# A change to a kernel

A Trainium2 kernel in Tile for eight cores. Each change is traced through the code before it is run; then its result is given, and at the end why.

## The inputs

From the reference program:

~~~python
kernel_name = 'mk_seq_postln_d1_jaxref_r4_feef26'
_drawn_inputs = setup_float32
def setup_float32(seed: int=0):
    np.random.seed(seed)
    _w = jnp.asarray
    def _L0_attn_setup():
        import jax, jax.numpy as jnp
        import numpy as np
        B, N, C = (8, 1024, 256)
        key = jax.random.key(0)
        k1, k2, k3 = jax.random.split(key, 3)
        x = jax.random.normal(k1, (B, N, C), dtype=jnp.float32)
        w_qkv = jax.random.normal(k2, (3 * C, C), dtype=jnp.float32) * C ** (-0.5)
        w_conv1 = jax.random.normal(k3, (C,), dtype=jnp.float32) * C ** (-0.5)
        return {'x': x, 'w_qkv': w_qkv, 'w_conv1': w_conv1}
    _L0_attn_in = _L0_attn_setup()
    def _L0_ffn_setup():
        import jax, jax.numpy as jnp
        import numpy as np
        D = 256
        H = 192
        E = 8
        K = 2
        NS = 2
        ROUTE_SCALE = 1.0
        def _gated_mlp(x, w1, w2):
            h = x @ w1.T
            y, g = jnp.split(h, 2, axis=-1)
            return y * jax.nn.silu(g) @ w2.T
        key = jax.random.key(0)
        ks = jax.random.split(key, 6)
        s = 0.02
        return {'x': jax.random.normal(ks[0], (2, 256, D), jnp.float32), 'gate_w': jax.random.normal(ks[1], (E, D), jnp.float32) * s, 'W1': jax.random.normal(ks[2], (E, 2 * H, D), jnp.float32) * s, 'W2': jax.random.normal(ks[3], (E, D, H), jnp.float32) * s, 'Ws1': jax.random.normal(ks[4], (2 * NS * H, D), jnp.float32) * s, 'Ws2': jax.random.normal(ks[5], (D, NS * H), jnp.float32) * s}
    _L0_ffn_in = _L0_ffn_setup()
    _d = {'L0_attn_x': _L0_attn_in['x'], 'L0_attn_w_qkv': _L0_attn_in['w_qkv'], 'L0_attn_w_conv1': _L0_attn_in['w_conv1'], 'L0_ffn_gate_w': _L0_ffn_in['gate_w'], 'L0_ffn_W1': _L0_ffn_in['W1'], 'L0_ffn_W2': _L0_ffn_in['W2'], 'L0_ffn_Ws1': _L0_ffn_in['Ws1'], 'L0_ffn_Ws2': _L0_ffn_in['Ws2']}
    _x0 = _d['L0_attn_x']
    _d['L0_attn_x'] = jax.random.normal(jax.random.fold_in(jax.random.key(0), 1), (2, 2048, 256), dtype=_x0.dtype)
    del _x0
    return _d
def setup_float32(seed=0):
    import zlib
    import numpy as np
    out = dict(_drawn_inputs(seed))
    spreads = {}
    factors = {'L0_ffn_gate_w': 8.0,
     'L0_ffn_W1': 8.0,
     'L0_ffn_W2': 8.0,
     'L0_ffn_Ws1': 2.875,
     'L0_ffn_Ws2': 2.794}
    for name, (base, spread) in spreads.items():
        noise = np.random.default_rng([zlib.crc32(name.encode()), seed]).standard_normal(out[name].shape)
        drawn = base * np.exp(spread * noise) if base else spread * noise
        out[name] = jnp.asarray(drawn.astype(out[name].dtype))
    for name, factor in factors.items():
        out[name] = (out[name] * factor).astype(out[name].dtype)
    return out
def setup_inputs():
    return {k: jnp.asarray(v).astype(jnp.bfloat16) for k, v in setup_float32(0).items()}
~~~

## The kernel

This version passes the check below.

~~~python
import ml_dtypes
import numpy as np
import concourse.tile as tile
from concourse import mybir
import concourse.bass as bass
import concourse.bass_isa as bass_isa
from concourse.replica_groups import get_cc_xor_peer_info
F32 = mybir.dt.float32
BF = mybir.dt.bfloat16
AF = mybir.ActivationFunctionType
ALU = mybir.AluOpType
AX = mybir.AxisListType
def input_shard_spec():
    return {
        "L0_attn_x": ("core_a", ("core_b", "hbm"), None),
        "L0_ffn_W1": (("core_a", "core_b"), None, "hbm"),
        "L0_ffn_W2": (("core_a", "core_b"), "hbm", None),
    }
def kernel(tc, ins, outs):
    nc = tc.nc
    x = ins["L0_attn_x"][:, :, :]
    wqkv = ins["L0_attn_w_qkv"][:, :]
    wc1 = ins["L0_attn_w_conv1"][:]
    gw = ins["L0_ffn_gate_w"]
    W1 = ins["L0_ffn_W1"]
    W2 = ins["L0_ffn_W2"]
    Ws1 = ins["L0_ffn_Ws1"][:, :]
    Ws2 = ins["L0_ffn_Ws2"][:, :]
    out = outs[0][:, :, :]
    NB = -1.0e30
    EPS = 1e-5
    tblnp = np.zeros((8, 128, 16), np.float32)
    for c in range(8):
        for q in range(8):
            own = (q // 4) == (c // 4)
            tblnp[c, :, q] = 0.0 if own else NB
            tblnp[c, :, 8 + q] = 1.0 if own else 0.0
    tbl_d = nc.inline_tensor(tblnp, name="own_sel_table")
    id_d = nc.inline_tensor(np.eye(128).astype(ml_dtypes.bfloat16), name="own_ident")
    from contextlib import ExitStack
    es = ExitStack()
    with es:
        cst = es.enter_context(tc.tile_pool(name="cst", bufs=1))
        wkl = es.enter_context(tc.tile_pool(name="wkl", bufs=12))
        dr = es.enter_context(tc.tile_pool(name="dr", bufs=1, space=bass.MemoryType.DRAM))
        wk = es.enter_context(tc.tile_pool(name="wk", bufs=4))
        pbig = es.enter_context(tc.tile_pool(name="pbig", bufs=4, space=bass.MemoryType.PSUM))
        pz = es.enter_context(tc.tile_pool(name="pz", bufs=1, space=bass.MemoryType.PSUM))
        psm = es.enter_context(tc.tile_pool(name="psm", bufs=2, space=bass.MemoryType.PSUM))
        ident = cst.tile([128, 128], BF, name="ident")
        cw = cst.tile([128, 2], BF, name="cw")
        x_sb = cst.tile([128, 4, 256], BF, name="x_sb")
        wq = cst.tile([128, 6, 256], BF, name="wq")
        wqv = wqkv.rearrange("(k p) d -> p k d", p=128)
        xv = x.flatten().rearrange("(p i d) -> p i d", p=128, i=4)
        nc.sync.dma_start(out=wq[:, 0:2, :], in_=wqkv[0:256, :].rearrange("(p k) d -> p k d", k=2))
        nc.scalar.dma_start(out=cw[:], in_=wc1.rearrange("(p k) -> p k", k=2))
        nc.sync.dma_start(out=x_sb[:, 0:2, :], in_=xv[:, 0:2, :])
        nc.sync.dma_start(out=x_sb[:, 2:4, :], in_=xv[:, 2:4, :])
        nc.sync.dma_start(out=ident[:], in_=id_d[:, :])
        nc.sync.dma_start(out=wq[:, 2:4, :], in_=wqv[:, 2:4, :])
        ws1n = cst.tile([128, 2, 768], BF, name="ws1n")
        w1n = cst.tile([128, 2, 384], BF, name="w1n")
        for e in range(2):
            nc.sync.dma_start(out=w1n[64 * e:64 * e + 64, :, :], in_=W1[e, :, :].rearrange("(s p j) d -> p s (j d)", s=2, p=64))
        nc.sync.dma_start(out=ws1n[:], in_=Ws1.rearrange("(s p j) d -> p s (j d)", s=2, p=128))
        spid = nc.sync.partition_id()
        tbl = cst.tile([128, 16], F32, name="tbl")
        nc.sync.dma_start(out=tbl[:], in_=tbl_d[:, :, :][bass.ds(spid, 1), :, :].rearrange("o r f -> (o r) f"))
        nc.sync.dma_start(out=wq[:, 4:6, :], in_=wqv[:, 4:6, :])
        gwn = cst.tile([128, 256], BF, name="gwn")
        nc.vector.memset(gwn[:], 0.0)
        nc.sync.dma_start(out=gwn[0:8, :], in_=gw[:, :])
        w2n = cst.tile([128, 2, 192], BF, name="w2n")
        ws2n = cst.tile([128, 2, 384], BF, name="ws2n")
        nc.scalar.preload_act_table_set("natural_log_exp_and_others")
        recv1 = cst.tile([128, 8, 2], F32, name="recv1")
        w1all = cst.tile([128, 8, 768], BF, name="w1all")
        w2all = cst.tile([128, 8, 384], BF, name="w2all")
        recvm = cst.tile([128, 8, 1], F32, name="recvm")
        recva = cst.tile([128, 8, 3], F32, name="recva")
        every = [cst.tile([128, 8, 256], BF, name="every%d" % i) for i in range(4)]
        cc = es.enter_context(tc.collective(
            replica_groups=[list(range(8))],
            shared_outs=[recv1[:], recvm[:], recva[:], w1all[:], w2all[:]] + [e[:] for e in every], sems=10))
        ET = mybir.EngineType
        es.enter_context(tc.manual_schedule(engines={ET.PE, ET.Activation, ET.DVE, ET.Pool}))
        ones = cst.tile([128, 512], BF, name="ones")
        nc.vector.memset(ones[:], 1.0)
        wd = cst.tile([128, 4, 128], BF, name="wd")
        nc.vector.memset(wd[:], 0.0)
        nhalf = cst.tile([128, 1], F32, name="nhalf")
        nc.vector.memset(nhalf[:], -0.5)
        om = cst.tile([128, 128], BF, name="om")
        nc.vector.memset(om[:], -1.0 / 256.0)
        dum = cst.tile([128, 1], F32, name="dum")
        nc.gpsimd.partition_all_reduce(dum[:], nhalf[:], 128, bass_isa.ReduceOp.max)
        warm = pz.tile([128, 512], F32, name="z1")
        for n in (512, 512, 512, 256):
            nc.tensor.matmul(warm[:, 0:n], lhsT=ones[:, 0:128], rhs=ones[:, 0:n], start=True, stop=True)
        def evac(dst, src, eng):
            if eng == "v":
                nc.vector.tensor_copy(dst, src)
            else:
                nc.scalar.copy(dst, src)
        def transposes(dst, blocks, eng):
            n = len(blocks)
            pt = pbig.tile([128, n, 128], BF, name="big")
            for i, b in enumerate(blocks):
                nc.tensor.transpose(pt[:, i, :b.shape[0]], b, ident[:b.shape[0], :b.shape[0]])
            evac(dst, pt[:], eng)
        xT = cst.tile([128, 2, 512], BF, name="xT")
        xcT = cst.tile([128, 2, 512], BF, name="xcT")
        wkT = cst.tile([128, 2, 2, 128], BF, name="wkT")
        wvT = cst.tile([128, 2, 2, 128], BF, name="wvT")
        gwT = cst.tile([128, 2, 8], BF, name="gwT")
        gwf = cst.tile([128, 2, 8], F32, name="gwf")
        gwc = cst.tile([128, 2, 2, 8], BF, name="gwc")
        ws1T = cst.tile([128, 2, 768], BF, name="ws1T")
        ws2T = cst.tile([128, 2, 384], BF, name="ws2T")
        w1m = cst.tile([128, 768], BF, name="w1m")
        w2m = cst.tile([128, 384], BF, name="w2m")
        def w1b(p, k, j, s):
            c = (3 * s + j) * 128
            return ws1T[:, k, c:c + 128] if p == 4 else w1all[:, 2 * p + k, c:c + 128]
        def w2b(p, j):
            c = 128 * j
            return ws2T[:, :, c:c + 128] if p == 4 else w2all[:, 2 * p:2 * p + 2, c:c + 128]
        yq = cst.tile([128, 15, 512], BF, name="yq")
        cy = cst.tile([128, 12], F32, name="cy")
        xs = cst.tile([128, 2, 512], BF, name="xs")
        order = [4, 0, 1, 2, 3]
        def u_wk(eng):
            transposes(wkT[:].rearrange("p a b c -> p (a b) c"),
                       [wq[:, 2 + kc, 128 * kd:128 * kd + 128] for kd in range(2) for kc in range(2)], eng)
        def u_ws1(s, eng):
            pt = pbig.tile([128, 2, 384], BF, name="big")
            for kd in range(2):
                for j in range(3):
                    nc.tensor.transpose(pt[:, kd, 128 * j:128 * j + 128], ws1n[:, s, 256 * j + 128 * kd:256 * j + 128 * kd + 128], ident[:])
            evac(ws1T[:, :, 384 * s:384 * s + 384], pt[:], eng)
        def u_ws2(eng):
            transposes(ws2T[:].rearrange("p k (j d) -> p (k j) d", j=3),
                       [ws2n[:, kd, :].rearrange("p (q j) -> p q j", j=3)[:, :, j] for kd in range(2) for j in range(3)], eng)
        def u_w1(s, eng):
            transposes(w1m[:, 384 * s:384 * s + 384].rearrange("p (b q) -> p b q", q=128),
                       [w1n[:, s, 128 * j:128 * j + 128] for j in range(3)], eng)
        def u_w2(eng):
            transposes(w2m[:].rearrange("p (j d) -> p j d", j=3),
                       [w2n[:].rearrange("p e (q j) -> p e q j", j=3)[:, :, :, j] for j in range(3)], eng)
        LATE = {12, 13, 14}
        BIAS = {10, 11}
        ypt = {}
        def u_ym(n, ks=(0, 1)):
            p, j = order[n // 3], n % 3
            if 0 in ks:
                ypt[n] = pz.tile([128, 512], F32, name="z1") if n == 11 else pbig.tile([128, 512], F32, name="big")
            for k in ks:
                nc.tensor.matmul(ypt[n][:], lhsT=w1b(p, k, j, 0), rhs=(xs if n in LATE else xcT)[:, k, :], start=(k == 0), stop=(k == 1))
        def u_ye(n, eng):
            yp = ypt[n]
            if n in BIAS:
                nc.scalar.activation(yq[:, n, :], yp[:], AF.Identity, bias=cy[:, n:n + 1], scale=1.0)
            else:
                evac(yq[:, n, :], yp[:], eng)
        def u_y(n, eng):
            u_ym(n)
            u_ye(n, eng)
        st1 = cst.tile([128, 4, 6], F32, name="st1")
        mv1 = cst.tile([128, 4, 2], F32, name="mv1")
        vxe = cst.tile([128, 4], F32, name="vxe")
        def u_xst(i):
            nc.vector.bn_stats(st1[:, i, :], x_sb[:, i, :])
        def u_xagg():
            for i in range(4):
                nc.vector.bn_aggr(mv1[:, i, :], st1[:, i, :])
            nc.vector.tensor_scalar(vxe[:].unsqueeze(2), mv1[:, :, 1:2], EPS, None, op0=ALU.add)
        gps = []
        def u_gwt():
            gps.append(pbig.tile([128, 2, 128], BF, name="big"))
            for k in range(2):
                nc.tensor.transpose(gps[0][:, k, :], gwn[:, 128 * k:128 * k + 128], ident[:])
        def u_gw():
            nc.vector.tensor_copy(gwT[:], gps[0][:, :, 0:8])
        xgp = []
        def u_gwc1():
            gm_ps = psm.tile([128, 8], F32, name="sm")
            xgp.append(gm_ps)
            for k in range(2):
                nc.tensor.matmul(gm_ps[:], lhsT=om[:], rhs=gwT[:, k, :], start=(k == 0), stop=(k == 1))
        def u_gwc2():
            nc.vector.tensor_tensor(out=gwf[:], in0=gwT[:], in1=xgp[0][:].unsqueeze(1).to_broadcast([128, 2, 8]), op=ALU.add)
            nc.vector.tensor_copy(gwc[:, 0, :, :], gwf[:])
            nc.vector.tensor_tensor(out=gwc[:, 1, :, :], in0=gwf[:], in1=gwc[:, 0, :, :], op=ALU.subtract)
        def u_xg():
            xg_ps = pz.tile([128, 4, 8], F32, name="z0")
            xgp.append(xg_ps)
            for i in range(4):
                for n, (k, h) in enumerate(kh):
                    nc.tensor.matmul(xg_ps[:, i, :], lhsT=xT[:, k, 128 * i:128 * i + 128], rhs=gwc[:, h, k, :],
                                     start=(i == 0 and n == 0), stop=False, skip_group_check=True)
        nwsb = cst.tile([128, 2], BF, name="nwsb")
        wvp = []
        def u_wv1():
            pt = pbig.tile([128, 2, 2, 128], BF, name="big")
            wvp.append(pt)
            for kd in range(2):
                for kc in range(2):
                    nc.tensor.transpose(pt[:, kd, kc, :], wq[:, 4 + kc, 128 * kd:128 * kd + 128], ident[:])
        def u_wv2():
            nc.scalar.copy(wvT[:], wvp[0][:])
        def u_wvm():
            nw_ps = psm.tile([128, 2], F32, name="sm")
            for kd in range(2):
                for kc in range(2):
                    nc.tensor.matmul(nw_ps[:, kd:kd + 1], lhsT=wq[:, 4 + kc, 128 * kd:128 * kd + 128], rhs=om[:, 0:1], start=(kc == 0), stop=(kc == 1))
            wvp.append(nw_ps)
        def u_wvm2():
            nc.vector.tensor_copy(nwsb[:], wvp[1][:])
        def u_xT(k, eng):
            transposes(xT[:, k, :].rearrange("p (b c) -> p b c", c=128), [x_sb[:, i, 128 * k:128 * k + 128] for i in range(4)], eng)
        kh = [(k, h) for k in range(2) for h in range(2)]
        def split(dst, src, scale=None):
            if scale is None:
                nc.vector.tensor_copy(dst[:, :, 0:1], src.unsqueeze(2))
                nc.vector.tensor_tensor(out=dst[:, :, 1:2], in0=src.unsqueeze(2), in1=dst[:, :, 0:1], op=ALU.subtract)
            else:
                nc.vector.tensor_scalar(dst[:, :, 0:1], src.unsqueeze(2), scale, None, op0=ALU.mult)
                nc.vector.scalar_tensor_tensor(out=dst[:, :, 1:2], in0=src.unsqueeze(2), scalar=scale, in1=dst[:, :, 0:1],
                                               op0=ALU.mult, op1=ALU.subtract)
        ub = psm.tile([128, 256], F32, name="sm")
        for k in range(2):
            nc.tensor.matmul(ub[:], lhsT=cw[:, k:k + 1].to_broadcast([128, 128]), rhs=wq[:, k, :], start=(k == 0), stop=(k == 1))
        agent = cst.tile([128, 4], F32, name="agent")
        scr = cst.tile([128, 4, 256], F32, name="scr")
        for i in range(4):
            nc.vector.tensor_tensor_reduce(out=scr[:, i, :], in0=x_sb[:, i, :], in1=ub[:], scale=1.0 / 16.0, scalar=0.0,
                                           op0=ALU.mult, op1=ALU.add, accum_out=agent[:, i:i + 1])
        u_xT(0, "a")
        u_xT(1, "a")
        u_wk("a")
        agb = cst.tile([128, 4, 2], BF, name="agb")
        split(agb, agent[:])
        scol_ps = psm.tile([128, 2], F32, name="sm")
        for k in range(2):
            for h in range(2):
                for i in range(4):
                    nc.tensor.matmul(scol_ps[:, k:k + 1], lhsT=x_sb[:, i, 128 * k:128 * k + 128], rhs=agb[:, i, h:h + 1],
                                     start=(i == 0 and h == 0), stop=(i == 3 and h == 1))
        u_xst(0)
        scol = cst.tile([128, 2, 2], BF, name="scol")
        split(scol, scol_ps[:])
        mn_ps = pz.tile([128, 512], F32, name="z1")
        for k in range(2):
            nc.tensor.matmul(mn_ps[:], lhsT=om[:], rhs=xT[:, k, :], start=(k == 0), stop=(k == 1))
        klp = psm.tile([128, 2], F32, name="sm")
        for c in range(2):
            for n, (k, h) in enumerate(kh):
                nc.tensor.matmul(klp[:, c:c + 1], lhsT=wkT[:, k, c, :], rhs=scol[:, k, h:h + 1], start=(n == 0), stop=(n == 3))
        kl_sb = cst.tile([128, 2], F32, name="kl_sb")
        nc.vector.tensor_copy(kl_sb[:], klp[:])
        inc1 = cc.remote_dma_broadcast_einops(recv1[:], kl_sb[:], remote_sem=cc.sems[0], repeat="R p f -> S p R f")
        cc.wait_inc(cc.sems[0], inc1, acquire=[recv1[:]])
        u_w1(0, "a")
        u_ws1(0, "a")
        u_wv1()
        u_wv2()
        u_w1(1, "a")
        def u_xc(k):
            nc.vector.tensor_tensor(out=xcT[:, k, :], in0=xT[:, k, :], in1=mn_ps[:], op=ALU.add)
        u_xc(0)
        def send_w1(g):
            sl = slice(384 * g, 384 * g + 384)
            incw = cc.remote_dma_broadcast_einops(w1all[:, :, sl], w1m[:, sl], remote_sem=cc.sems[(7, 9)[g]], repeat="R p f -> S p R f")
            cc.wait_inc(cc.sems[(7, 9)[g]], incw, acquire=[w1all[:, :, sl]])
        def send_w2():
            incw2 = cc.remote_dma_broadcast_einops(w2all[:], w2m[:], remote_sem=cc.sems[8], repeat="R p f -> S p R f")
            cc.wait_inc(cc.sems[8], incw2, acquire=[w2all[:]])
        send_w1(0)
        klw = cst.tile([128, 2, 8], F32, name="klw")
        nc.vector.tensor_tensor(out=klw[:], in0=recv1[:].rearrange("p r c -> p c r"),
                                in1=tbl[:, 8:16].unsqueeze(1).to_broadcast([128, 2, 8]), op=ALU.mult)
        klc = cst.tile([128, 2], F32, name="klc")
        nc.vector.tensor_reduce(out=klc[:].unsqueeze(2), in_=klw[:], axis=AX.X, op=ALU.add)
        km1 = cst.tile([128, 1], F32, name="km1")
        nc.vector.tensor_reduce(out=km1[:], in_=klc[:], axis=AX.X, op=ALU.max)
        nc.vector.memset(w2n[:, 0, 0:1], 0.0)
        nc.vector.memset(ws2n[:, 0, 0:1], 0.0)
        nc.sync.dma_start(out=w2n[:], in_=W2[:, :, :].rearrange("e p h -> p e h"))
        nc.sync.dma_start(out=ws2n[:], in_=Ws2.rearrange("(k p) h -> p k h", p=128))
        u_xc(1)
        kmx = cst.tile([128, 1], F32, name="kmx")
        nc.gpsimd.partition_all_reduce(kmx[:], km1[:], 128, bass_isa.ReduceOp.max)
        kld = cst.tile([128, 2], F32, name="kld")
        nc.vector.tensor_scalar(kld[:], klc[:], kmx[:], None, op0=ALU.subtract)
        kw = pz.tile([128, 512], F32, name="z0")
        nc.tensor.matmul(kw[:], lhsT=ones[:, 0:128], rhs=ones[:], start=True, stop=True)
        u_ym(0)
        ecol = cst.tile([128, 2], F32, name="ecol")
        nc.scalar.activation(ecol[:], kld[:], AF.Exp)
        ecb = cst.tile([128, 2, 2], BF, name="ecb")
        split(ecb, ecol[:])
        u_xst(1)
        u_gwt()
        u_ye(0, "a")
        u_gw()
        u_ym(1)
        b_ps = psm.tile([128, 3], F32, name="sm")
        for kd in range(2):
            for n, (k, h) in enumerate(kh):
                nc.tensor.matmul(b_ps[:, kd:kd + 1], lhsT=wq[:, 4 + k, 128 * kd:128 * kd + 128], rhs=ecb[:, k, h:h + 1], start=(n == 0), stop=(n == 3))
        for n, (k, h) in enumerate(kh):
            nc.tensor.matmul(b_ps[:, 2:3], lhsT=ones[:, 0:128], rhs=ecb[:, k, h:h + 1], start=(n == 0), stop=(n == 3))
        bb = cst.tile([128, 2, 2], BF, name="bb")
        split(bb, b_ps[:, 0:2])
        rin = cst.tile([128, 1], F32, name="rin")
        nc.vector.reciprocal(rin[:], b_ps[:, 2:3])
        u_xst(2)
        u_ye(1, "a")
        u_ws1(1, "a")
        l_ps = psm.tile([128, 4], F32, name="sm")
        for i in range(4):
            for n, (k, h) in enumerate(kh):
                nc.tensor.matmul(l_ps[:, i:i + 1], lhsT=xT[:, k, 128 * i:128 * i + 128], rhs=bb[:, k, h:h + 1], start=(n == 0), stop=(n == 3))
        lm = cst.tile([128, 1], F32, name="lm")
        nc.vector.tensor_reduce(out=lm[:], in_=l_ps[:], axis=AX.X, op=ALU.max)
        u_xst(3)
        gm = cst.tile([128, 1], F32, name="gm")
        nc.gpsimd.partition_all_reduce(gm[:], lm[:], 128, bass_isa.ReduceOp.max)
        nlm = cst.tile([128, 1], F32, name="nlm")
        nc.vector.tensor_scalar(nlm[:], gm[:], rin[:], -1.0, op0=ALU.mult, op1=ALU.mult)
        u_gwc1()
        u_gwc2()
        u_ym(2)
        u_ym(3)
        u_ym(4)
        u_ym(5)
        u_ye(2, "a")
        pf = cst.tile([128, 4], F32, name="pf")
        nc.scalar.activation(pf[:], l_ps[:], AF.Exp, bias=nlm[:], scale=rin[:])
        pc = cst.tile([128, 4, 2], BF, name="pc")
        split(pc, pf[:])
        u_xagg()
        incm = cc.remote_dma_broadcast_einops(recvm[:], nlm[:], remote_sem=cc.sems[1], repeat="R p f -> S p R f")
        cc.wait_inc(cc.sems[1], incm, acquire=[recvm[:]])
        u_ye(3, "a")
        u_ye(4, "a")
        u_w2("a")
        u_ye(5, "a")
        yps = psm.tile([128, 3, 2], F32, name="sm")
        for k in range(2):
            for i in range(4):
                nc.tensor.matmul(yps[:, k, :], lhsT=x_sb[:, i, 128 * k:128 * k + 128], rhs=pc[:, i, :], start=(i == 0), stop=(i == 3))
        for i in range(4):
            nc.tensor.matmul(yps[:, 2, :], lhsT=ones[:, 0:128], rhs=pc[:, i, :], start=(i == 0), stop=(i == 3))
        avs = cst.tile([128, 3], F32, name="avs")
        nc.vector.tensor_reduce(out=avs[:].unsqueeze(2), in_=yps[:], axis=AX.X, op=ALU.add)
        inca = cc.remote_dma_broadcast_einops(recva[:], avs[:], remote_sem=cc.sems[2], repeat="R p f -> S p R f")
        cc.wait_inc(cc.sems[2], inca, acquire=[recva[:]])
        send_w1(1)
        send_w2()
        mm = cst.tile([128, 8], F32, name="mm")
        nc.vector.scalar_tensor_tensor(out=mm[:], in0=recvm[:].rearrange("p r o -> p (r o)"), scalar=-1.0, in1=tbl[:, 0:8], op0=ALU.mult, op1=ALU.add)
        nM = cst.tile([128, 1], F32, name="nM")
        nc.vector.tensor_reduce(out=nM[:], in_=mm[:], axis=AX.X, op=ALU.max, negate=True)
        wall = cst.tile([128, 8], F32, name="wall")
        nc.scalar.activation(wall[:], mm[:], AF.Exp, bias=nM[:], scale=1.0)
        u_ws2("v")
        u_wvm()
        u_y(6, "a")
        u_xg()
        u_y(7, "a")
        ycw = cst.tile([128, 3, 8], F32, name="ycw")
        nc.vector.tensor_tensor(out=ycw[:], in0=recva[:].rearrange("p r c -> p c r"),
                                in1=wall[:].unsqueeze(1).to_broadcast([128, 3, 8]), op=ALU.mult)
        yc = cst.tile([128, 3], F32, name="yc")
        nc.vector.tensor_reduce(out=yc[:].unsqueeze(2), in_=ycw[:], axis=AX.X, op=ALU.add)
        u_wvm2()
        yb = cst.tile([128, 2, 2], BF, name="yb")
        split(yb, yc[:, 0:2])
        ac_ps = psm.tile([128, 2], F32, name="sm")
        for c in range(2):
            for n, (k, h) in enumerate(kh):
                nc.tensor.matmul(ac_ps[:, c:c + 1], lhsT=wvT[:, k, c, :], rhs=yb[:, k, h:h + 1], start=(n == 0), stop=False)
            for k in range(2):
                nc.tensor.matmul(ac_ps[:, c:c + 1], lhsT=nwsb[:, k:k + 1].to_broadcast([128, 128]), rhs=yb[:, k, 0:1], start=False, stop=(k == 1))
        avcb = cst.tile([128, 2, 2], BF, name="avcb")
        rtot = cst.tile([128, 1], F32, name="rtot")
        nc.vector.reciprocal(rtot[:], yc[:, 2:3])
        split(avcb, ac_ps[:], rtot[:])
        avcol = cst.tile([128, 2], F32, name="avcol")
        nc.vector.tensor_scalar(avcol[:], ac_ps[:], rtot[:], None, op0=ALU.mult)
        u_y(8, "a")
        q_ps = psm.tile([128, 20], F32, name="sm")
        for i in range(4):
            for k in range(2):
                nc.tensor.matmul(q_ps[:, i:i + 1], lhsT=xT[:, k, 128 * i:128 * i + 128], rhs=avcb[:, k, 0:1], start=(k == 0), stop=(k == 1))
        for k in range(2):
            nc.tensor.matmul(q_ps[:, 4:5], lhsT=avcb[:, k, 0:1].to_broadcast([128, 128]), rhs=avcb[:, k, 0:1], start=(k == 0), stop=(k == 1))
        var = cst.tile([128, 4], F32, name="var")
        nc.vector.scalar_tensor_tensor(out=var[:], in0=q_ps[:, 0:4], scalar=2.0 / 256.0, in1=vxe[:], op0=ALU.mult, op1=ALU.add)
        mva = cst.tile([128, 1], F32, name="mva")
        nc.vector.tensor_scalar(mva[:], q_ps[:, 4:5], 1.0 / 256.0, None, op0=ALU.mult)
        ev = cst.tile([128, 4], F32, name="ev")
        xga = xgp[1]
        for n, (k, h, g) in enumerate([(k, h, g) for k in range(2) for h, g in ((0, 0), (0, 1), (1, 0))]):
            nc.tensor.matmul(xga[:], lhsT=avcb[:, k, h:h + 1].to_broadcast([128, 128]),
                             rhs=gwc[:, g, k, :].unsqueeze(1).to_broadcast([128, 4, 8]), start=False, stop=(n == 5), skip_group_check=True)
        lnv = cst.tile([128, 4], F32, name="lnv")
        nc.scalar.activation(lnv[:], var[:], AF.Ln, bias=mva[:], scale=1.0)
        R = cst.tile([128, 4], F32, name="R")
        nc.scalar.activation(R[:], lnv[:], AF.Exp, scale=-0.5)
        m8 = cst.tile([128, 4, 8], F32, name="m8")
        df = cst.tile([128, 4, 8], F32, name="df")
        dfr = cst.tile([128, 4, 8], F32, name="dfr")
        msk = cst.tile([128, 4, 8], F32, name="msk")
        for i in range(4):
            nc.vector.max(out=m8[:, i, :], in_=xga[:, i, :])
        nc.vector.tensor_tensor(out=df[:], in0=xga[:], in1=m8[:, :, 0:1].to_broadcast([128, 4, 8]), op=ALU.subtract)
        u_ym(9)
        for n in range(12):
            p, j = order[n // 3], n % 3
            for k in range(2):
                nc.tensor.matmul(q_ps[:, 5 + n:6 + n], lhsT=w1b(p, k, j, 0), rhs=avcb[:, k, 0:1], start=(k == 0), stop=(k == 1))
        dg = cst.tile([128, 4, 128], BF, name="dg")
        nc.scalar.activation(dg[:, 1, :], ident[:], AF.Copy, scale=R[:, 1:2])
        nc.vector.tensor_scalar(dg[:, 0, :], ident[:], R[:, 0:1], None, op0=ALU.mult)
        nc.vector.tensor_tensor(out=dfr[:], in0=df[:], in1=R[:].unsqueeze(2).to_broadcast([128, 4, 8]), op=ALU.mult)
        ex = cst.tile([128, 4, 8], F32, name="ex")
        u_ye(9, "a")
        nc.scalar.activation(ex[:], dfr[:], AF.Exp)
        nc.scalar.preload_act_table_set("silu_and_others")
        for i in range(2, 4):
            nc.vector.tensor_scalar(dg[:, i, :], ident[:], R[:, i:i + 1], None, op0=ALU.mult)
        sme = cst.tile([128, 4], F32, name="sme")
        Wball = cst.tile([128, 5, 512], BF, name="Wball")
        x1T = cst.tile([128, 2, 512], BF, name="x1T")
        def rbm(pool, name, h):
            rb = pool.tile([128, 256], F32, name=name)
            nc.tensor.matmul(rb[:], lhsT=ones[:, 0:128], rhs=dg[:, 2 * h:2 * h + 2, :].rearrange("p i t -> p (i t)"), start=True, stop=True)
            return rb
        def f_x1(k, h, rb):
            sl = slice(256 * h, 256 * h + 256)
            nc.vector.scalar_tensor_tensor(out=x1T[:, k, sl], in0=xcT[:, k, sl], scalar=avcol[:, k:k + 1], in1=rb[:],
                                           op0=ALU.add, op1=ALU.mult)
        u_ym(10, (0,))
        rb0 = rbm(psm, "sm", 0)
        nc.vector.tensor_copy(cy[:], q_ps[:, 5:17])
        f_x1(0, 0, rb0)
        nc.vector.tensor_reduce(out=sme[:], in_=ex[:], axis=AX.X, op=ALU.add)
        f_x1(1, 0, rb0)
        rb1 = rbm(psm, "sm", 1)
        u_ym(10, (1,))
        u_ym(11)
        FULL = {7, 8} | BIAS | LATE
        A, B, C = (0, 256, (0, 1)), (256, 128, (2,)), (384, 128, (3,))
        def zt(i):
            return zb[0][:, i, :] if i < 2 else zb[i - 1][:]
        s_t = {}
        a_t = {}
        def f_gm(P, ns):
            t0, T, _ = P
            L = len(ns)
            gp = pbig.tile([128, L, T], F32, name="big")
            for m, n in enumerate(ns):
                p, j = order[n // 3], n % 3
                for k in range(2):
                    nc.tensor.matmul(gp[:, m, :], lhsT=w1b(p, k, j, 1), rhs=x1T[:, k, t0:t0 + T], start=(k == 0), stop=(k == 1))
            return gp
        def f_gs(P, ns, gp):
            t0, T, _ = P
            L = len(ns)
            s = wkl.tile([128, 512], BF, name="s")
            s = s[:, :L * T].rearrange("p (l t) -> p l t", l=L)
            nc.scalar.activation(s, gp[:], AF.Silu)
            s_t[P, ns] = s
        def f_g(P, ns):
            f_gs(P, ns, f_gm(P, ns))
        t_t = {}
        def f_m(P, ns):
            t0, T, _ = P
            L = len(ns)
            s = s_t[P, ns]
            t1 = wkl.tile([128, 512], BF, name="t1")
            t1 = t1[:, :L * T].rearrange("p (l t) -> p l t", l=L)
            done = [n in FULL or P is not A for n in ns]
            if all(done):
                nc.vector.tensor_tensor(out=t1, in0=yq[:, ns[0]:ns[0] + L, t0:t0 + T], in1=s, op=ALU.mult)
            else:
                for m, n in enumerate(ns):
                    if done[m]:
                        nc.vector.tensor_tensor(out=t1[:, m, :], in0=yq[:, n, t0:t0 + T], in1=s[:, m, :], op=ALU.mult)
                    else:
                        nc.vector.scalar_tensor_tensor(out=t1[:, m, :], in0=yq[:, n, t0:t0 + T], scalar=cy[:, n:n + 1], in1=s[:, m, :],
                                                       op0=ALU.add, op1=ALU.mult)
            t_t[P, ns] = t1
            if ns[0] < 3:
                a_t[P, ns] = t1
        def f_w(P, ns, eng):
            t0, T, _ = P
            L = len(ns)
            a = wk.tile([128, 512], BF, name="a")
            a = a[:, :L * T].rearrange("p (l t) -> p l t", l=L)
            w0, w1 = ns[0] // 3, ns[-1] // 3
            wb = Wball[:, w0:w1 + 1, t0:t0 + T]
            if w0 == w1 and L > 1:
                wb = wb.to_broadcast([128, L, T])
            e = nc.gpsimd if eng == "p" else nc.vector
            e.tensor_tensor(out=a, in0=t_t[P, ns], in1=wb, op=ALU.mult)
            a_t[P, ns] = a
        def f_z(P, ns):
            a = a_t[P, ns]
            for m, n in enumerate(ns):
                p, j = order[n // 3], n % 3
                for c, i in enumerate(P[2]):
                    nc.tensor.matmul(zt(i).rearrange("p (k d) -> p k d", k=2), lhsT=a[:, m, 128 * c:128 * c + 128], rhs=w2b(p, j),
                                     start=False, stop=(n == 14), skip_group_check=True)
        def f_res(P):
            for c, i in enumerate(P[2]):
                for k in range(2):
                    nc.tensor.matmul(zt(i)[:, 128 * k:128 * k + 128], lhsT=xs[:, k, 128 * i:128 * i + 128], rhs=ident[:],
                                     start=(c == 0 and k == 0), stop=False, skip_group_check=True)
        rse = cst.tile([128, 4], F32, name="rse")
        wm = cst.tile([128, 4, 8], F32, name="wm")
        wt = cst.tile([8, 512], BF, name="wt")
        wt_d = dr.tile([2, 2048], BF, name="wt_d")
        def gate1():
            nc.vector.reciprocal(rse[:], sme[:])
            nc.vector.tensor_tensor(out=msk[:], in0=xga[:], in1=m8[:, :, 1:2].to_broadcast([128, 4, 8]), op=ALU.is_ge)
            nc.vector.tensor_tensor(out=wm[:], in0=ex[:], in1=rse[:].unsqueeze(2).to_broadcast([128, 4, 8]), op=ALU.mult)
            nc.vector.tensor_tensor(out=wd[:, :, 0:8], in0=wm[:], in1=msk[:], op=ALU.mult)
        def gate2():
            wt_ps = psm.tile([128, 512], BF, name="sm")
            for i in range(4):
                nc.tensor.transpose(wt_ps[:, 128 * i:128 * i + 128], wd[:, i, :], ident[:])
            nc.scalar.copy(wt[:], wt_ps[0:8, :])
            nc.sync.dma_start(out=wt_d[:, :].rearrange("h (p t) -> p h t", p=4), in_=wt[:])
            for p in (0, 2):
                for h in range(2):
                    nc.sync.dma_start(out=Wball[64 * h:64 * h + 64, 1 + p:3 + p, :].rearrange("q p t -> q (p t)"),
                                      in_=wt_d[h:h + 1, 512 * p:512 * p + 1024].to_broadcast([64, 1024]))
        t_st = cst.tile([128, 4, 6], F32, name="st2")
        mv2 = cst.tile([128, 4, 2], F32, name="mv2")
        ve2 = cst.tile([128, 4], F32, name="ve2")
        lv2 = cst.tile([128, 4], F32, name="lv2")
        r2 = cst.tile([128, 4], F32, name="r2")
        nmr = cst.tile([128, 4], F32, name="nmr")
        mine = [cst.tile([128, 256], BF, name="mine%d" % i) for i in range(4)]
        zc = cst.tile([128, 256], F32, name="zc")
        outv = out.rearrange("b n d -> (b n d)").rearrange("(r p i d) -> p r i d", r=8, p=128, i=4)
        def ln_stats(P):
            for i in P[2]:
                nc.vector.bn_stats(t_st[:, i, :], zt(i))
            for i in P[2]:
                nc.vector.bn_aggr(mv2[:, i, :], t_st[:, i, :])
        def ln_pow(P):
            sl = slice(P[2][0], P[2][-1] + 1)
            L = len(P[2])
            if P is not A:
                nc.scalar.activation(lv2[:, sl], mv2[:, sl, 1], AF.Ln, bias=ev[:, sl], scale=1.0)
                nc.scalar.activation(r2[:, sl], lv2[:, sl], AF.Exp, scale=-0.5)
                return
            nc.vector.tensor_tensor(out=ve2[:, sl].unsqueeze(2), in0=mv2[:, sl, 1:2], in1=ev[:, sl].unsqueeze(2), op=ALU.add)
            nc.gpsimd.tensor_tensor(out=r2[:, sl], in0=ve2[:, sl], in1=nhalf[:].to_broadcast([128, L]), op=ALU.pow)
        def ln_nmr(P):
            sl = slice(P[2][0], P[2][-1] + 1)
            nc.vector.scalar_tensor_tensor(out=nmr[:, sl].unsqueeze(2), in0=mv2[:, sl, 0:1], scalar=-1.0, in1=r2[:, sl].unsqueeze(2), op0=ALU.mult, op1=ALU.mult)
        def ln_out(i, eng):
            if i == 3:
                nc.vector.tensor_scalar(zc[:], zt(i), mv2[:, i, 0:1], None, op0=ALU.subtract)
                nc.vector.tensor_scalar(mine[i][:], zc[:], r2[:, i:i + 1], None, op0=ALU.mult)
            elif eng == "v":
                nc.vector.tensor_scalar(mine[i][:], zt(i), mv2[:, i, 0:1], r2[:, i:i + 1], op0=ALU.subtract, op1=ALU.mult)
            else:
                nc.scalar.activation(mine[i][:], zt(i), AF.Identity, bias=nmr[:, i:i + 1], scale=r2[:, i:i + 1])
        def ln_send(n0):
            sem = cc.sems[3 + n0]
            for arm in tc.SwitchCoreId([ET.Pool], n=128):
                me = arm.logical % 8
                base = arm.logical - me
                to = get_cc_xor_peer_info(arm.logical, me, node_id_4=arm.node_id_4)
                if me:
                    cc.remote_dma(every[n0][:, me, :], mine[n0][:], remote_sem=sem, pid=to.peer_pid,
                                  routing_id=to.peer_routing_id, dma_engine_mask=to.peer_dma_mask)
                else:
                    n = 0
                    for r in range(1, 8):
                        frm = get_cc_xor_peer_info(base + r, r, node_id_4=arm.node_id_4)
                        n += bin(frm.peer_dma_mask).count("1")
                    cc.wait_inc(sem, n, acquire=[every[n0][:]])
            with tc.If(spid == 0):
                nc.sync.dma_start(out=outv[:, 0, n0, :], in_=mine[n0][:])
                nc.sync.dma_start(out=outv[:, 1:8, n0, :], in_=every[n0][:, 1:8, :])
        def yadd(n, eng):
            e = nc.gpsimd if eng == "p" else nc.vector
            sl = slice(0 if n in FULL else 256, 512)
            e.tensor_scalar(yq[:, n, sl], yq[:, n, sl], cy[:, n:n + 1], None, op0=ALU.add)
        G = [(A, (0, 1)), (A, (2,)), (B, (0, 1, 2)), (C, (0, 1, 2))]
        G += [(A, (n, n + 1)) for n in range(3, 15, 2)]
        G += [(P, (n, n + 1, n + 2)) for P in (B, C) for n in range(3, 15, 3)]
        ENG = "    vvvpvv" + "vpvv" + "vvvv"
        g = lambda *q: [f_g(*G[i]) for i in q]
        m = lambda *q: [f_m(*G[i]) for i in q]
        w = lambda *q: [f_w(*G[i], ENG[i]) for i in q]
        z = lambda *q: [f_z(*G[i]) for i in q]
        yadd(7, "p")
        yadd(8, "p")
        for n in (0, 1, 2):
            yadd(n, "p")
        g(1)
        gate1()
        nc.vector.tensor_scalar(ev[:], var[:], mva[:], EPS, op0=ALU.add, op1=ALU.mult)
        zb = {0: pz.tile([128, 2, 256], F32, name="z0")}
        g0 = f_gm(*G[0])
        gate2()
        f_gs(*G[0], g0)
        g(4)
        u_ye(10, "a")
        g(5)
        u_ye(11, "a")
        m(1)
        for k in range(2):
            nc.vector.tensor_scalar(xs[:, k, :], xcT[:, k, :], avcol[:, k:k + 1], None, op0=ALU.add)
        f_res(A)
        m(0)
        g(6)
        zb[1] = pz.tile([128, 256], F32, name="z1")
        m(4)
        g(7)
        z(1, 0)
        u_y(12, "a")
        m(5)
        g(8)
        f_x1(0, 1, rb1)
        f_x1(1, 1, rb1)
        u_y(13, "a")
        m(6)
        g(9)
        m(7)
        w(4)
        u_y(14, "a")
        g(2)
        m(8)
        w(5)
        f_res(B)
        z(4)
        w(6, 7)
        m(9)
        g(3)
        z(5)
        m(2)
        w(8)
        zb[2] = psm.tile([128, 256], F32, name="sm")
        f_res(C)
        g(10)
        z(6)
        w(9)
        m(3)
        for n in (3, 4, 5):
            yadd(n, "v")
        g(14)
        z(7)
        m(10)
        g(11)
        z(2, 8)
        w(10)
        m(14)
        for n in (6, 9):
            yadd(n, "v")
        g(15)
        z(9)
        w(14)
        m(11)
        w(11)
        g(12)
        m(15)
        w(15)
        z(3, 10)
        ln_stats(A)
        ln_pow(A)
        m(12)
        w(12)
        g(16)
        z(11)
        ln_nmr(A)
        g(13)
        m(16)
        ln_out(0, "a")
        w(16)
        z(14)
        g(17)
        m(13)
        ln_out(1, "a")
        w(13)
        ln_send(0)
        ln_send(1)
        z(12)
        nc.scalar.preload_act_table_set("natural_log_exp_and_others")
        m(17)
        w(17)
        z(13, 15)
        ln_stats(B)
        ln_pow(B)
        z(16, 17)
        ln_nmr(B)
        ln_out(2, "a")
        ln_send(2)
        ln_stats(C)
        ln_pow(C)
        ln_out(3, "v")
        ln_send(3)
~~~

## The check

Each version is built for the chip and then run in the instruction-level simulator with its race detector on. The run must end, and the outputs must be finite and agree with the reference within bounds. A version can fail by a data race, a semaphore race, a deadlock, NaN or inf, wrong values, a read of memory that it has not written, or a refusal by the build. The simulator fills memory that was never written with NaN and refuses most reads of bytes that still belong to an earlier tile. Tile gives a tile its slot at its first write; tiles of one tag take their slots in the order in which the code first writes them, while other ready work may be reordered; a deadlock over slots is found when the kernel is built.

## Change 1, to the kernel above

~~~diff
--- before.py
+++ after.py
@@ -82,7 +82,7 @@
         every = [cst.tile([128, 8, 256], BF, name="every%d" % i) for i in range(4)]
         cc = es.enter_context(tc.collective(
             replica_groups=[list(range(8))],
-            shared_outs=[recv1[:], recvm[:], recva[:], w1all[:], w2all[:]] + [e[:] for e in every], sems=10))
+            shared_outs=[recv1[:], recvm[:], recva[:], w1all[:], w2all[:]] + [e[:] for e in every], sems=11))
         ET = mybir.EngineType
         es.enter_context(tc.manual_schedule(engines={ET.PE, ET.Activation, ET.DVE, ET.Pool}))
         ones = cst.tile([128, 512], BF, name="ones")
@@ -581,7 +581,9 @@
                 to = get_cc_xor_peer_info(arm.logical, me, node_id_4=arm.node_id_4)
                 if me:
                     cc.remote_dma(every[n0][:, me, :], mine[n0][:], remote_sem=sem, pid=to.peer_pid,
-                                  routing_id=to.peer_routing_id, dma_engine_mask=to.peer_dma_mask)
+                                  routing_id=to.peer_routing_id, dma_engine_mask=to.peer_dma_mask, local_sem=cc.sems[10])
+                    if n0 == 3:
+                        cc.wait_inc(cc.sems[10], 4 * bin(to.peer_dma_mask).count("1"), acquire_for_writing=[t[:] for t in mine], block_collective=True)
                 else:
                     n = 0
                     for r in range(1, 8):
~~~

### Trace

1. Hunks.
 - Hunk 1: `sems=10` becomes `sems=11`, so `cc.sems[10]` exists; `shared_outs` is unchanged.
 - Hunk 2: in `ln_send`, the `me != 0` arm passes `local_sem=cc.sems[10]` to `cc.remote_dma`. When `n0 == 3`, it adds `cc.wait_inc(cc.sems[10], 4 * popcount, acquire_for_writing=[t[:] for t in mine], block_collective=True)`. It touches `mine0..3` (each [128,256] BF), one semaphore and the Pool queue. No tile, PSUM bank, tag or shape changes.

2. Is index 10 in range and unused? `recv1` uses 0, `recvm` 1, `recva` 2, `ln_send` uses `cc.sems[3 + n0]` = 3..6, `send_w1` uses `(7, 9)[g]`, and `send_w2` uses 8. Ten is therefore new, and eleven entries cover it. One more of the 256 on the core, of which some are reserved, is small. Nothing else increments or waits on index 10.

3. Increments by hand for a core with `me = 1`.
 - Call order is `ln_send(0)`, `ln_send(1)`, `ln_send(2)`, `ln_send(3)`.
 - Let c be `bin(to.peer_dma_mask).count("1")`; `to` depends only on `arm.logical`, `me` and `arm.node_id_4`, so c is the same in all four calls.
 - If each engine in the mask posts one local increment, the local semaphore ends at c, 2c, 3c, 4c after the four sends. The only wait asks for 4c.
 - For `me = 7` the mask may differ, but it comes from that core's own `to`, so the product is still its own total.

4. Does a local completion really post c? The receiver's code sums `bin(frm.peer_dma_mask).count("1")` over r = 1..7, with `frm` computed from the sender's identity (`base + r, r`). So one remote send posts c on the remote side, one per masked engine. The Trainium skill's DMA page says each participating engine's last descriptor adds one to the semaphore, which supports c locally too. The same page says ordinary SWDGE posts from all 16 engines; here the mask limits them, and the remote count fits the mask. The body that posts `local_sem` is not printed, so this remains the main uncertainty.

5. Can different increments meet the wait? The DMA page warns that two transfers sharing one semaphore can satisfy an intermediate threshold early. Here the threshold is the full sum of every increment ever posted, 4c. An early completion of send 3 cannot replace a missing piece of send 0, because no surplus exists. There is no clear in the kernel's code and no second wait on index 10. That suspicion closes.

6. Core `me = 0` takes the `else` arm: it sends nothing and does not wait on `cc.sems[10]`. Its semaphore stays at 0 with no waiter, so no wait there can hang.

7. Who else accesses `mine`, since the acquire counts as a write? Writers are `ln_out(0, "a")`, `ln_out(1, "a")`, `ln_out(2, "a")` on ScalarE and `ln_out(3, "v")` on VectorE, all traced before `ln_send(3)`. Readers are the remote sends and `nc.sync.dma_start(out=outv[:, 0, n0, :], in_=mine[n0][:])` under `tc.If(spid == 0)`. The acquire comes after the sync reads of `mine[0..2]` and before the sync read of `mine[3]`; Tile orders both.

8. Could that ordering make a cycle? The last Pool block may now wait for the sync blocks of sends 0..2. On core 0, those wait for `every[0..2]`, filled by sends 0..2 of the other cores, each issued before its own last block. On cores 1..7 the `If` body is not taken. The sync block of send 3 waits for Pool's block 3, while Pool's block 3 needs no data from that sync block. Within the arm, `remote_dma` is issued before its wait, so the wait does not hold back its own fourth send. No cycle appears.

9. Does the acquire disturb bytes? It declares readiness to write; no instruction writes `mine` afterwards. The later sync read of `mine[3]` on core 0 still gets what `ln_out(3, "v")` wrote. Pool has no later compute work than `ln_send(3)`; `nc.gpsimd` work such as `f_w(..., "p")` precedes it, so the wait stalls nothing needed elsewhere. No operand is in PSUM, which Pool may not touch.

10. `block_collective=True` appears on no other printed call, and its code is not shown. By its placement it concerns ending the collective after local completion; nothing printed makes it conflict.

11. Weighing: no certain fault is found. The riskiest new access is the 4c wait; it closes on c being constant over four sends and on the mask-based count that already matches the remote side. The residual risk is a different local count, giving a hang or early wait. Forecast: the version runs to the end with unchanged outputs.

Verdict before the run: it passes the check (chance of passing: 77 in 100).

### Result

The version passed the check.

## Why change 1 passed

A near version deadlocked:

~~~text
concourse.bass_interp.DeadlockException: Deadlock detected!
 Core 3 deadlocked waiting for Sem97 (barrier_Pool_Activation_PE_DVE_SP_release), sem=0 is_ge 1 in instruction I-3343
 Core 3 deadlocked waiting for Sem107 (collective_6_88), sem=0 is_ge 80 in instruction I-5681
~~~

From that version to this one:

~~~diff
--- before.py
+++ after.py
@@ -574,5 +574,4 @@
             else:
                 nc.scalar.activation(mine[i][:], zt(i), AF.Identity, bias=nmr[:, i:i + 1], scale=r2[:, i:i + 1])
-        sent = {}
         def ln_send(n0):
             sem = cc.sems[3 + n0]
@@ -584,7 +583,6 @@
                     cc.remote_dma(every[n0][:, me, :], mine[n0][:], remote_sem=sem, pid=to.peer_pid,
                                   routing_id=to.peer_routing_id, dma_engine_mask=to.peer_dma_mask, local_sem=cc.sems[10])
-                    sent[me] = sent.get(me, 0) + bin(to.peer_dma_mask).count("1")
                     if n0 == 3:
-                        cc.wait_inc(cc.sems[10], sent[me], acquire_for_writing=[t[:] for t in mine], block_collective=True)
+                        cc.wait_inc(cc.sems[10], 4 * bin(to.peer_dma_mask).count("1"), acquire_for_writing=[t[:] for t in mine], block_collective=True)
                 else:
                     n = 0
~~~

`cc.wait_inc(cc.sems[10], 4 * bin(to.peer_dma_mask).count("1"), ..., block_collective=True)` executes as a Pool wait, so its total must equal what one core's sends deliver. `ln_send` is called four times. A core with `me` other than 0 runs one arm per call and sends once in it, adding c, the bits of `to.peer_dma_mask`, to `cc.sems[10]`. Four sends give 4c, and all are issued before the wait.

The near version kept `sent[me]` in a Python dict while every arm was traced. `tc.SwitchCoreId([ET.Pool], n=128)` with `me = arm.logical % 8` gives 16 arms per `me`. With equal masks over those arms, the first arm of a given `me` at `n0 == 3` asked for 3*16c + c = 49c, and the last for 64c. Only 4c could arrive, so Pool blocked.

The message fits: core 3 misses the barrier release that names Pool, and a collective semaphore stands at 0 waiting for 80. Likely that is `cc.sems[6]`: core 3 runs the `else` count only as join padding after its blocked arm. A `cc.sems[10]` at 0 would contradict four completed sends. The message names no slot.

The deciding rule comes from the tools' settled behaviour of blocking waits and from the code: a runtime wait takes the increments of the executed path, not of all traced arms.

On a chip. No chip run of this version is shown, and a pass in the simulator leaves that open.

The trace in hindsight. The forecast was right. Step 3 decided it: four calls, one send each, 4c.

Step 5, "no second wait on index 10": every announced count is also waited for at the kernel's end. Step 2, "Nothing else increments or waits on index 10", misses that wait and the join's padding.

Step 6, "Its semaphore stays at 0 with no waiter": the join pads the `me = 0` arm up to the largest arm total, and the end waits for it.

Step 7, "the acquire counts as a write" and "Tile orders both": `acquire_for_writing=` makes later writes of `mine` wait for the count, not later reads, so the later sync read of `mine[3]` is not held by it.

Step 10 guessed "ending the collective": `block_collective=True` makes a Pool wait that holds this collective's later sends, signals and waits.

Step 4 rested on the unprinted `local_sem` handling; the pass settles that the local count reaches 4c in the simulator.

To carry over. When a blocking wait's total is computed inside `tc.SwitchCoreId`, count the increments of the one arm a core runs in each call; a Python counter keyed by `me` also sums arms that core never executes.
